# A change to a kernel

A Trainium2 kernel in raw Bass. Each change is traced through the code before it is run; then its result is given, and at the end why.

## The inputs

From the reference program:

~~~python
kernel_name = 'mk_flamingo_gated_d2_seqx_r8_62fad8'
~~~

The reference program's inputs, by name, type and shape:

~~~text
x: float32 [128, 64, 128]
ctx_1024: float32 [128, 64, 128]
mask_BxS2_bf0: bool [128, 64]
g_xattn: float32 [2]
g_ffn: float32 [2]
L0_xattn_Wq: float32 [128, 128]
L0_xattn_bq: float32 [128]
L0_xattn_Wk: float32 [128, 128]
L0_xattn_bk: float32 [128]
L0_xattn_Wv: float32 [128, 128]
L0_xattn_bv: float32 [128]
L0_xattn_Wo: float32 [128, 128]
L0_xattn_bo: float32 [128]
L0_ffn_W1: float32 [8, 128, 512]
L0_ffn_b1: float32 [8, 512]
L0_ffn_W2: float32 [8, 512, 128]
L0_ffn_b2: float32 [8, 128]
L0_ffn_Wr: float32 [128, 8]
L0_ffn_br: float32 [8]
L1_xattn_Wq: float32 [128, 128]
L1_xattn_bq: float32 [128]
L1_xattn_Wk: float32 [128, 128]
L1_xattn_bk: float32 [128]
L1_xattn_Wv: float32 [128, 128]
L1_xattn_bv: float32 [128]
L1_xattn_Wo: float32 [128, 128]
L1_xattn_bo: float32 [128]
L1_ffn_sim_matrix: float32 [128, 16]
L1_ffn_gates: float32 [16]
L1_ffn_q_proj: float32 [16, 128, 128]
L1_ffn_k_proj: float32 [16, 128, 128]
L1_ffn_v_proj: float32 [16, 128, 128]
L1_ffn_o_proj: float32 [16, 128, 128]
~~~

## The kernel

This version passes the check below. Parts that the changes do not touch are left out, as marked.

~~~python
from contextlib import ExitStack
import numpy as np
import concourse.bass as bass
from concourse import mybir
ALU = mybir.AluOpType
ACT = mybir.ActivationFunctionType
AX_X = mybir.AxisListType.X
F32 = mybir.dt.float32
F32R = mybir.dt.float32r
BF16 = mybir.dt.bfloat16
I32 = mybir.dt.int32
U32 = mybir.dt.uint32
U8 = mybir.dt.uint8
P = 128
SEQS, LEN, D = 128, 64, 128
N = SEQS * LEN
# ... lines 17 to 20 left out
E0, F0 = 8, 512
E1 = 16
FJ = F0 // P
RING0 = 6
# ... lines 25 to 29 left out
SLOTS = N // P + E0 - 1
WHOLE = SLOTS // RING0 - 1
REGION = N + (E0 + 2) * P
ROWW = 2 * D + 1
# ... lines 34 to 39 left out
class Steps:
    def __init__(self, eng, sem, unit, per_unit):
        self.eng, self.sem, self.unit, self.per_unit, self.n = eng, sem, unit, per_unit, 0
    def free(self, ins):
        self.n += 1
        ins.then_inc(self.sem, 1)
    def wait(self):
        self.eng.wait_ge(self.sem, self.unit * self.per_unit + self.n)
# ... lines 48 to 56 left out
def flamingo(nc, a, out):
    ctx = ExitStack()
    with ctx:
        ctx.enter_context(nc.allow_non_contiguous_dma("small constant loads"))
        def sb(name, shape, dt=F32):
            return ctx.enter_context(nc.sbuf_tensor(name, shape, dt))
        def bank(name):
            return ctx.enter_context(nc.psum_tensor(name, [P, 512], F32))
        def sem(name):
            return ctx.enter_context(nc.semaphore(name))
        sorted_in = nc.dram_tensor("sorted_in", (E0 * REGION, ROWW), F32, kind="Internal").ap()
        ctx_cols = nc.dram_tensor("ctx_cols", (UNITS * P, UNIT), F32, kind="Internal").ap()
        sorted_out = nc.dram_tensor("sorted_out", (SLOTS * P, D), F32, kind="Internal").ap()
# ... lines 70 to 134 left out
        on = sb("on", [P, 2, D])
# ... lines 136 to 160 left out
        placei = sb("placei", [P, UNITS, 2], I32)
        tiles = sb("tiles", [P, E0])
        tilesi = sb("tilesi", [P, E0], I32)
        tend = [sb(f"tend{k}", [P, E0 // 2 + E0]) for k in range(2)]
        at_slot = sb("at_slot", [P, 1])
        full = sb("full", [P, E0 - 1])
        moved = sb("moved", [P, E0 - 1])
        shifted = sb("shifted", [P, 1])
        slot_col = sb("slot_col", [P, 2])
        slot_table = sb("slot_table", [1, 2, SLOTS], I32)
        warm = sb("warm", [P, 2])
        padi = sb("padi", [P, E0], I32)
        zrow = sb("zrow", [P, ROWW])
        width = sb("width", [P, 2])
        dvar = sb("dvar", [P, 2])
        dnorm = sb("dnorm", [P, 2])
        nrm = sb("nrm", [P, 2])
        rnrm = sb("rnrm", [P, 2])
        gm = sb("gm", [P, 2, E1])
        fb = sb("fb", [P, 2, 2, E1])
        idle = sb("idle", [P, 2])
        gtop = sb("gtop", [P, 2])
        wg = [sb(f"wg{b}", [P, 2, E1]) for b in range(4)]
        smx = sb("smx", [P, 2])
        sd = sb("sd", [P, 2, LEN])
        pbd = sb("pbd", [P, 2, 2, LEN])
        srs = sb("srs", [P, 2])
        with ExitStack() as raw:
            proj_raw = raw.enter_context(nc.sbuf_tensor("proj_raw", [P, E1, 4, D], F32))
        proj_lo = sb("proj_lo", [P, E1, 4, D], F32R)
        with ExitStack() as first:
            def sb_first(name, shape):
                return first.enter_context(nc.sbuf_tensor(name, shape, F32))
            w1, w2 = (sb_first(n, [P, E0 * F0]) for n in ("w1", "w2"))
            xs = [sb_first(f"xs{b}", [P, ROWW]) for b in range(RING0)]
            xsT = [sb_first(f"xsT{b}", [P, P]) for b in range(2)]
# ... lines 197 to 203 stand in the diff
        hn_hi = [sb(f"hn_hi{b}", [P, UNIT], F32R) for b in range(2)]
        hn_lo = [sb(f"hn_lo{b}", [P, UNIT], F32R) for b in range(2)]
        qkv = [[sb(f"qkv{b}{t}", [P, 3, D]) for t in range(2)] for b in range(2)]
        scaled = [sb(f"scaled{b}", [P, 4 * D]) for b in range(SCALED)]
        sums = sb("sums", [P, 4, D])
        halves = sb("halves", [P, 2, 2, D])
        oall = sb("oall", [P, 2, D])
        qkT = sb("qkT", [P, 2, UNIT])
        pbT = sb("pbT", [P, UNIT])
        ohT = sb("ohT", [P, UNIT])
        oh_hi = sb("oh_hi", [P, UNIT], F32R)
        oh_lo = sb("oh_lo", [P, UNIT], F32R)
        res = [sb(f"res{b}", [P, 2, D]) for b in range(2)]
        m0 = bank("m0")
        m1 = bank("m1")
        s_bank = [bank(f"s_bank{j}") for j in range(QUADS)]
        tb = bank("tb")
        po = bank("po")
        entry_bank = (tb, po)
        part_bank = (s_bank[0:2], s_bank[2:4])
        names = ("vec_ln", "pool_ln", "xn_ready", "residual_ready",
                 "xc_in_psum", "xcT_ready", "qk_in_psum", "k_ready", "qk_ready", "keys_placed", "v_in_psum", "v_ready", "scores_in_psum",
                 "max_ready", "scores_ready", "exp_ready", "probT_in_psum", "probT_ready", "pv_in_psum",
                 "vec_rden", "heads_ready", "oT_in_psum", "oT_ready", "y_in_psum", "x_mid_ready", "pad_row_ready",
                 "pool_pad", "vec_ln2", "pool_ln2", "xn2_ready", "x1T_in_psum", "x1T_ready",
                 "logits_in_psum", "logits_ready", "exp8_ready")
        only = ({"exp8_ready"}, {"pad_row_ready", "pool_pad"})
        s = [{n: sem(f"{n}_{l}") for n in names if n not in only[1 - l]} for l in range(2)]
        rnames = ("router_steps", "onehot_ready", "rank_in_psum", "rank_steps", "pos_ready")
        route = {n: sem(n) for n in rnames}
        x_loaded = [[sem(f"x_loaded_{l}_{par}") for par in range(2)] for l in range(2)]
# ... lines 235 to 241 stand in the diff
        dense_added = sem("dense_added")
        upper_ready = sem("upper_ready")
        split_done = sem("split_done")
        fnames = ("nrm_steps", "nrm_ready", "gate_steps", "gate_logits", "wexp_ready", "w_ready",
                  "hn_lo_ready", "oh_lo_ready", "qk1_in_psum", "qk1_ready", "s1_in_psum",
                  "s1_ready", "p1_ready", "vec_s1", "vec_p1", "pn_ready", "pT_in_psum", "pT_ready", "o1_in_psum",
                  "o1_ready", "row_sums", "sum_steps", "res_ready")
        f = {n: sem(f"f_{n}") for n in fnames}
# ... lines 250 to 256 stand in the diff
                                          "y_in_psum", "vec_y", "y_ready")}
        def apart(eng):
            eng.sem_inc(passed, 1)
        block = ctx.enter_context(nc.Block())
        def exists(unit):
            return not isinstance(unit, int) or 0 <= unit < UNITS
        def wait(eng, semaphore, count):
            if not isinstance(count, int) or count > 0:
                eng.wait_ge(semaphore, count)
        def units(eng, body):
            for u in range(-2, 2):
                body(u, u % 2)
            with eng.Fori(1, UNITS // 2 - 2) as i:
                for par in range(2):
                    body(i * 2 + par, par)
            for u in range(UNITS - 4, UNITS + 2):
                body(u, u % 2)
        def upper_units(eng, body):
            for u in range(-5, UNITS + 2):
                body(u)
        def parts_until(u):
            return sum(E1 * exists(w) + 4 * exists(w - 1) for w in range(u))
        def part_no(u, kind, k):
            return parts_until(u) + (k if kind == "q" else E1 * exists(u) + k)
        def added_no(u, kind, k):
            before = sum((E1 - 1) * exists(w) + 3 * exists(w - 1) for w in range(u))
            return before + (k - 1 if kind == "q" else (E1 - 1) * exists(u) + k - 1)
        def bank_of(t, kind, k):
            if kind == "q":
                return entry_bank[t] if k < 2 else part_bank[t][k % 2]
            return part_bank[t][k % 2]
        def slots(eng, body, load=None, split=None, late=0):
            def pieces(i, n):
                if split and late <= n < late + 4:
                    split(i, n - late)
            for sl in range(-2, RING0):
                body(sl, sl % RING0, sl % 2, sl // RING0)
            for start, stop, loads, splits in ((1, 3, True, False), (3, 9, True, True), (9, WHOLE, False, True)):
                with eng.Fori(start, stop) as i:
                    for n in range(RING0):
                        if loads and load and n < 4:
                            load(i, n)
                        body(i * RING0 + n, n, n % 2, i)
                        if splits:
                            pieces(i, n)
            for sl in range(WHOLE * RING0, SLOTS):
                body(sl, sl % RING0, sl % 2, sl // RING0)
                if sl // RING0 == WHOLE:
                    pieces(WHOLE, sl % RING0)
        def flat(proj):
            return proj[:, :, :, :].rearrange("p e c n -> p (e c n)")
        def slot_exists(sl):
# ... lines 309 to 316 stand in the diff
        @block.sync
        def _(sp):
            def tokens(ap, u):
                return ap[bass.ds(u * UNIT, UNIT), :].rearrange("(t p) d -> p t d", p=P)
            def load_unit(v, par):
                sp.dma_start(xin[par][:, :, :], tokens(a["x"], v)).then_inc(x_loaded[0][par], 16)
                sp.dma_start(cin[par][:, :, :], tokens(a["ctx_1024"], v)).then_inc(ctx_loaded[0][par], 16)
            def place_keys(layer, v):
                q = s[layer]
                sp.wait_ge(q["k_ready"], v + 1)
                for r in range(4):
                    sp.dma_start(kx[r:P:4, r, :], kT[r:P:4, :]).then_inc(q["keys_placed"], 16)
            def store_context(v, par):
                sp.wait_ge(s[0]["xcT_ready"], v + 1)
                sp.dma_start(ctx_cols[bass.ds(v * P, P), :], xcT[par][:, 1, :]).then_inc(ctx_stored[par], 16)
            def load_expert(e):
                cols = slice(F0 * e, F0 * e + F0)
                sp.dma_start(w1[:, cols], a["L0_ffn_W1"][e]).then_inc(load["moe"], 16)
                sp.dma_start(w2[:, cols].rearrange("c (j n) -> c j n", n=D),
                             a["L0_ffn_W2"][e].rearrange("(j c) n -> c j n", c=P)).then_inc(load["moe"], 16)
            def body0(u, par):
                q = s[0]
                if exists(u + 3) and not (isinstance(u, int) and u < -1):
                    wait(sp, q["residual_ready"], u + 2)
                    wait(sp, q["xc_in_psum"], u + 2)
                    load_unit(u + 3, 1 - par)
                if exists(u + 2):
                    store_context(u + 2, par)
                    place_keys(0, u + 2)
                if isinstance(u, int):
                    if u == -1:
                        sp.dma_start(b2b[:, :], a["L0_ffn_b2"].rearrange("e n -> (e n)").partition_broadcast(P))\
# ... lines 349 to 359 stand in the diff
            sp.dma_start(wo[0][:, :], a["L0_xattn_Wo"]).then_inc(load["late"], 16)
            for l in range(2):
                sp.dma_start(bvcol[:, l:l + 1], a[f"L{l}_xattn_bv"].unsqueeze(1)).then_inc(load["late"], 16)
                sp.dma_start(bo_b[:, l, :], a[f"L{l}_xattn_bo"].partition_broadcast(P)).then_inc(load["late"], 16)
            for k, n in enumerate("qkvo"):
                sp.dma_start(wraw[:, k, :], a[f"L1_xattn_W{n}"]).then_inc(load["late"], 16)
            load_unit(1, 1)
            sp.dma_start(pad_u8[:, :], a["mask_BxS2_bf0"]).then_inc(load["pad"], 16)
            sp.dma_start(wr[:, :], a["L0_ffn_Wr"]).then_inc(load["late"], 16)
            sp.dma_start(brb[:, :], a["L0_ffn_br"].partition_broadcast(P)).then_inc(load["late"], 16)
# ... lines 370 to 376 stand in the diff
            def load_slot(sl, n, row):
# ... lines 378 to 395 stand in the diff
                    if v < 2:
                        sp.wait_ge(ctx_stored[par], 8 * UNITS)
                        sp.wait_ge(s[0]["v_in_psum"], UNITS)
                    else:
                        sp.wait_ge(s[1]["qk_in_psum"], v - 1)
                        sp.wait_ge(s[1]["v_in_psum"], v - 1)
                    sp.dma_start(xcT[par][:, 1, :], ctx_cols[P * v:P * v + P, :])\
                        .then_inc(ctx_loaded[1][par], 16)
            def store(v):
                if exists(v):
                    sp.wait_ge(f["res_ready"], v + 1)
                    sp.dma_start(tokens(out, v), res[v % 2][:, :, :]).then_inc(out_sem[v % 2], 16)
            def body1(u):
                load_context(u + 5)
                if exists(u + 3):
                    place_keys(1, u + 3)
                store(u - 2)
            upper_units(sp, body1)
            for par in range(2):
                sp.wait_ge(out_sem[par], 8 * UNITS)
        @block.gpsimd
        def _(g):
            done = Steps(g, setup["pool"], 0, 0)
            for t, v in ((ident[:, :], 0.0), (half_neg[:, :], -0.5), (minus[:, :], -1.0), (eps[:, :], EPS)):
                done.free(g.memset(t, v))
            done.wait()
            g.affine_select(out=ident[:, :], in_=ident[:, :], compare_op=ALU.not_equal, fill=1.0, base=0,
                            pattern=[[-1, P]], channel_multiplier=1).then_inc(setup["consts"], 1)
            for t, v in ((early_rows[:, :, 0:CHUNK], 1.0), (early_rows[:, :, CHUNK:LEN], 0.0),
                         (late_keys[:, :, 0:CHUNK], 0.0), (late_keys[:, :, CHUNK:LEN], MASKED / 32),
                         (vb[0][:, :, :, :, :], 0.0), (vb[1][:, :, :, :, :], 0.0), (onesf[:, :], 1.0),
                         (onesb[:, :], 1.0), (earlier[:, :], 1.0), (seen[:, 0, :], 0.0)):
                done.free(g.memset(t, v))
            done.wait()
            for v in vb:
                for h in range(2):
# ... lines 432 to 436 left out
            g.tensor_scalar(region0[:, :], iota[:, 0, 0:E0], float(REGION), None, ALU.mult)\
                .then_inc(setup["consts"], 1)
            def late_consts():
                for t, v in ((zrow[:, :], 0.0), (half_pos[:, :], 0.5), (width[:, :], float(D)),
# ... lines 441 to 444 left out
                g.wait_ge(load["pad"], 16)
# ... lines 446 to 450 left out
                g.iota(row_no[:, :], pattern=[[REGION, E0]], base=0, channel_multiplier=1,
                       allow_small_or_imprecise_dtypes=True).then_inc(setup["consts"], 1)
                g.wait_ge(setup["consts"], 3)
            def upper_consts():
# ... lines 455 to 457 left out
                for h in range(2):
                    rows = slice(LEN * h, LEN * h + LEN)
                    done(g.affine_select(out=causal[rows], in_=causal[rows], compare_op=ALU.is_ge, fill=MASKED,
                                         base=0, pattern=[[1, LEN]], channel_multiplier=-1))
                    done(g.affine_select(out=not_causal[rows], in_=not_causal[rows], compare_op=ALU.is_ge, fill=0.0,
                                         base=0, pattern=[[1, LEN]], channel_multiplier=-1))
            def gather(v):
                if exists(v):
# ... lines 466 to 469 left out
                    apart(g)
                    for t in range(2):
                        g.indirect_dma_start(
                            out=xin[par][:, t, :], out_offset=None, in_=sorted_out[:, :],
                            in_offset=bass.IndirectOffsetOnAxis(ap=placei[:, v, t:t + 1], axis=0),
                            bounds_check=SLOTS * P - 1, oob_is_err=True).then_inc(x_loaded[1][par], 16)
# ... lines 476 to 488 left out
            def deviation(sem, v, mean_var, var_eps, rstd_, shift_):
                step = Steps(g, sem, v, 4)
# ... lines 491 to 502 left out
                    g.wait_ge(setup["upper_steps"], 6)
                g.wait_ge(x_loaded[layer][par], (8 + 8 * layer) * (v - par + 2))
                wait(g, q["x_mid_ready"], v - 1)
                g.tensor_tensor(xb[par][:, :, :], xin[par][:, :, :], bcast(gbo[:, layer, :], 2, 1), ALU.add)\
                    .then_inc(q["residual_ready"], 1)
            def second_norm(layer, u):
                q = s[layer]
                g.wait_ge(q["vec_ln2"], 4 * u + 4)
                deviation(q["pool_ln2"], u, mvb, vareb, rstdb, shiftb)
            def apply_norm(v, par):
                g.wait_ge(s[0]["pool_ln"], 4 * v + 4)
                wait(g, s[0]["xc_in_psum"], v)
                apart(g)
                for t in range(2):
                    ins = g.tensor_scalar(xn[:, t, :], xin[par][:, t, :], rstd[:, t:t + 1],
                                          shift[:, 1, t:t + 1], ALU.mult, ALU.add)
                ins.then_inc(s[0]["xn_ready"], 1)
            def body0(u, par):
                if exists(u + 2):
                    norm(0, u + 2)
                    apply_norm(u + 2, par)
                if exists(u - 1):
                    second_norm(0, u - 1)
                if exists(u + 1):
                    residual(0, u + 1, 1 - par)
                if exists(u - 2):
                    g.wait_ge(route["pos_ready"], u - 1)
                    apart(g)
                    for t in range(2):
                        g.indirect_dma_start(
                            out=sorted_in[:, :],
                            out_offset=bass.IndirectOffsetOnAxis(ap=posi[par][:, t:t + 1], axis=0),
                            in_=xr[par][:, t, 0:ROWW], in_offset=None,
                            bounds_check=E0 * REGION - 1, oob_is_err=True).then_inc(scattered[par], 16)
                if isinstance(u, int) and u == 0:
                    upper_consts()
# ... lines 539 to 551 stand in the diff
                if slot_exists(sl + 2):
                    e = expert_of(g, sl + 2)
                    wait(g, b["hT_in_psum"], sl)
                    g.tensor_copy(w1_slot[(n + 2) % 3][:, :], w1[:, bass.ds(e * F0, F0)]).then_inc(b["w1_ready"], 1)
            def lower_proj(i, n):
                g.wait_ge(upper_ready, i * 4 + (n - 11))
                cols = bass.ds(i * (4 * SPLIT) + (n - 12) * SPLIT, SPLIT)
                g.tensor_tensor(flat(proj_lo)[:, cols], flat(proj_raw)[:, cols], flat(proj_hi)[:, cols], ALU.subtract)\
                    .then_inc(split_done, 1)
            slots(g, slot, split=lower_proj, late=1)
# ... lines 562 to 569 stand in the diff
            def hidden_length(v):
                if exists(v):
                    step = Steps(g, f["nrm_steps"], v, 2)
                    step(g.tensor_tensor(dvar[:, :], mvb[:, :, 1], width[:, :], ALU.mult))
                    step(g.tensor_tensor(dnorm[:, :], dvar[:, :], half_pos[:, 0:2], ALU.pow))
                    step.end()
                    g.tensor_tensor(nrm[:, :], dnorm[:, :], rstdb[:, :], ALU.mult).then_inc(f["nrm_ready"], 1)
            def lower_hidden(v):
                if exists(v):
                    g.wait_ge(s[1]["x1T_ready"], v + 1)
                    g.tensor_tensor(hn_lo[v % 2][:, :], hnT[:, :], hn_hi[v % 2][:, :], ALU.subtract)\
                        .then_inc(f["hn_lo_ready"], 1)
            def lower_heads(v):
                if exists(v):
                    g.wait_ge(f["o1_ready"], v + 1)
                    g.tensor_tensor(oh_lo[:, :], ohT[:, :], oh_hi[:, :], ALU.subtract).then_inc(f["oh_lo_ready"], 1)
            def add(u, kind, *ks):
                for k in ks:
                    add_part(u, kind, k)
            def add_part(u, kind, k):
                if exists(u if kind == "q" else u - 1):
                    m = added_no(u, kind, k)
                    g.wait_ge(dense_used[1], part_no(u, kind, k) + 1)
                    if k > 1:
                        g.wait_ge(dense_added, m)
                    if kind == "q":
                        into, cols = qkv[u % 2][1][:, :, :].rearrange("p c n -> p (c n)"), 3 * D
                    else:
                        into, cols = sums[:, :, :].rearrange("p g n -> p (g n)"), 4 * D
                    g.tensor_tensor(into, into, scaled[m % SCALED][:, 0:cols], ALU.add).then_inc(dense_added, 1)
            def body1(u):
                add(u, "q", 1, 2, 3)
                if exists(u + 3):
                    residual(1, u + 3, (u + 1) % 2)
                add(u, "q", 4, 5, 6, 7)
                if exists(u + 4):
# ... lines 606 to 619 left out
        def _(act):
            for k, n in enumerate(("L0_xattn_bq", "L0_xattn_bk", "L1_xattn_bq", "L1_xattn_bk")):
                act.dma_start(braw[:, k:k + 1], a[n].unsqueeze(1)).then_inc(load["first"], 16)
            act.dma_start(graw[:, 0:2], a["g_xattn"].partition_broadcast(P)).then_inc(load["scalar"], 16)
            act.dma_start(graw[:, 2:4], a["g_ffn"].partition_broadcast(P)).then_inc(load["scalar"], 16)
            act.dma_start(sgate[:, :], a["L1_ffn_gates"].partition_broadcast(P)).then_inc(load["scalar"], 16)
            act.wait_ge(load["scalar"], 48)
# ... lines 627 to 658 left out
            def copy_v(q, v, par):
                if exists(v):
                    act.wait_ge(q["v_in_psum"], v + 1)
                    wait(act, q["pv_in_psum"], 4 * v - 4)
                    for half in range(2):
                        rows = slice(64 * half, 64 * half + 64)
                        ins = act.activation(
                            vb[par][rows, :, :, half, 0:HD],
                            m0[rows, 0:256].rearrange("p (s r d) -> p s r d", s=4, r=8),
# ... lines 668 to 694 left out
                if exists(u):
                    act.wait_ge(q["probT_in_psum"], 4 * u + j + 1)
                    wait(act, q["pv_in_psum"], 4 * u + j - 1)
                    act.activation(pT[j % 2][:, :, :, :], tb[:, :].rearrange("p (r t n) -> p r t n", r=2, t=2),
                                   ACT.Copy).then_inc(q["probT_ready"], 1)
            def copy_oT(q, u):
                if exists(u):
                    act.wait_ge(q["oT_in_psum"], u + 1)
                    wait(act, q["y_in_psum"], u)
                    act.activation(oT[:, :, :], m0[:, 0:256].rearrange("p (t n) -> p t n", t=2), ACT.Copy)\
                        .then_inc(q["oT_ready"], 1)
            def small_exp(w):
                if exists(w):
                    act.wait_ge(s[0]["logits_ready"], w + 1)
                    act.activation(ex[:, :, 0:E0], lg[:, :, 0:E0], ACT.Exp).then_inc(s[0]["exp8_ready"], 1)
            def copy_x1T(w):
                if exists(w):
                    act.wait_ge(s[0]["x1T_in_psum"], w + 1)
                    act.activation(x1T[:, :, :], m0[:, 0:256].rearrange("p (t n) -> p t n", t=2), ACT.Copy)\
                        .then_inc(s[0]["x1T_ready"], 1)
            def body0(u, par):
                q = s[0]
                copy_oT(q, u - 1)
                copy_pT(q, u, 0)
                copy_pT(q, u, 1)
                small_exp(u - 2)
                copy_xcT(u + 2, par)
                apply_second_norm(0, u - 1, lambda t: xr[1 - par][:, t, 0:D], lambda t: xr[1 - par][:, t, D:2 * D])
                copy_pT(q, u, 2)
                exp_quad(q, u + 1, 0)
                keys(0, u + 2)
                copy_pT(q, u, 3)
                copy_x1T(u - 1)
                exp_quad(q, u + 1, 1)
                exp_quad(q, u + 1, 2)
                queries(0, u + 2)
# ... lines 731 to 737 stand in the diff
            act.wait_ge(routed["table"], 1)
            def slot(sl, n, par, rnd):
                if slot_exists(sl + 1):
                    e = expert_of(act, sl + 1)
                    act.wait_ge(b["hT_in_psum"], sl + 2)
                    wait(act, b["y_in_psum"], sl)
                    for j in range(FJ):
                        cols = slice(P * j, P * j + P)
# ... lines 746 to 752 stand in the diff
                    act.wait_ge(q["scores_ready"], 4 * v + SUBTRACTED.index(j) + 1)
                    wait(act, q["probT_in_psum"], 4 * v - 3 + j)
                    act.activation(prob[j][:, :, :, :].rearrange("p t r k -> p (t r k)"), s_bank[j][:, :],
                                   ACT.Exp, scale=SCALE).then_inc(q["exp_ready"], 1)
            def copy_hidden(v):
                if exists(v):
                    q = s[1]
                    act.wait_ge(q["x1T_in_psum"], v + 1)
                    act.activation(hn_hi[v % 2][:, :], m0[:, 0:256], ACT.Copy)
                    act.activation(hnT[:, :], m0[:, 0:256], ACT.Copy).then_inc(q["x1T_ready"], 1)
            def token_exp(v):
                if exists(v):
                    act.wait_ge(f["s1_ready"], v + 1)
                    for half in range(2):
                        rows = slice(64 * half, 64 * half + 64)
                        ins = act.activation(pbd[rows, :, half, :], sd[rows, :, :], ACT.Exp, scale=SCALE_H)
                    ins.then_inc(f["p1_ready"], 1)
            def token_weights(v):
                if exists(v):
                    act.wait_ge(f["pT_in_psum"], v + 1)
                    act.activation(pbT[:, :], m1[:, 0:256], ACT.Copy).then_inc(f["pT_ready"], 1)
            def token_heads(v):
                if exists(v):
                    act.wait_ge(f["o1_in_psum"], v + 1)
                    act.activation(oh_hi[:, :], m1[:, 0:256], ACT.Copy)
                    act.activation(ohT[:, :], m1[:, 0:256], ACT.Copy).then_inc(f["o1_ready"], 1)
            def gate_exp(v):
                if exists(v):
                    act.wait_ge(s[1]["logits_ready"], v + 1)
                    act.activation(ex[:, :, :], lg[:, :, :], ACT.Exp).then_inc(f["wexp_ready"], 1)
            def take(u, kind, *ks):
                for k in ks:
                    take_part(u, kind, k)
            def take_part(u, kind, k):
                v = u if kind == "q" else u - 1
                if exists(v):
# ... lines 789 to 799 left out
                    else:
                        for e in range(4):
                            cols = slice(D * e, D * e + D)
# ... lines 803 to 840 left out
        def _(v):
# ... lines 842 to 845 left out
            v.wait_ge(load["first"], 16 * 7)
# ... lines 847 to 879 left out
            def stats(sm, u, x, six, two):
# ... lines 881 to 883 left out
                apart(v)
# ... lines 885 to 887 left out
            def first_stats(layer, w, par):
                q = s[layer]
                if exists(w):
                    v.wait_ge(x_loaded[layer][par], (8 + 8 * layer) * (w - par + 2))
                    wait(v, q["xn_ready"], w)
                    apart(v)
                    stats(q["vec_ln"], w, xin[par], st6, mv)
            def second_stats(layer, u, x):
# ... lines 896 to 900 left out
                apart(v)
# ... lines 902 to 924 left out
            def router_logits(w):
                if exists(w):
# ... lines 927 to 930 left out
                    apart(v)
                    for t in range(2):
                        step.free(v.max(top[:, t, :], lg[:, t, 0:E0]))
            def router_choice(w):
                if exists(w):
                    v.wait_ge(route["router_steps"], ROUTER * w + 3)
                    apart(v)
# ... lines 938 to 963 left out
            def router_place(w, par):
                if exists(w):
                    v.tensor_scalar(xr[par][:, :, 2 * D], gate[:, :], tg[:, 2:3], None, ALU.mult)
                    v.wait_ge(route["rank_steps"], RANK * w + RANK)
                    v.tensor_copy(place[:, bass.ds(w, 1), :], posf[:, :].unsqueeze(1))
# ... lines 969 to 994 left out
            v.wait_ge(routed["count_in_psum"], 1)
            v.tensor_tensor(padi[:, :], m1[:, 0:E0], row_no[:, :], ALU.add).then_inc(routed["zero"], 1)
            step = Steps(v, routed["vector"], 0, 0)
            step(v.tensor_scalar(tilesi[:, :], m1[:, 0:E0], P / 2 - 0.5, 1.0 / P, ALU.add, ALU.mult))
            own = slice(E0 // 2, E0 // 2 + E0)
            step(v.tensor_copy(tend[0][:, own], tilesi[:, :]))
            step.free(v.tensor_copy(tiles[:, :], tilesi[:, :]))
            for k, d in enumerate((1, 2, 4)):
                src, dst = tend[k % 2], tend[1 - k % 2]
                step(v.tensor_tensor(dst[:, own], src[:, own], src[:, E0 // 2 - d:E0 // 2 + E0 - d], ALU.add))
            ends = tend[1]
            step.free(v.tensor_scalar(move[:, :], tiles[:, 0:E0 - 1], -float(P), float(REGION), ALU.mult, ALU.add))
            step(v.tensor_scalar(at_slot[:, :], ends[:, E0 // 2 + E0 - 1:E0 // 2 + E0], -1.0, slot_no[:, :],
                                 ALU.add, ALU.min))
            step.free(v.tensor_scalar(full[:, :], ends[:, E0 // 2:E0 // 2 + E0 - 1], at_slot[:, :], None, ALU.is_le))
            step(v.scalar_tensor_tensor(out=moved[:, :], in0=ends[:, E0 // 2:E0 // 2 + E0 - 1], scalar=at_slot[:, :],
                                        in1=move[:, :], op0=ALU.is_le, op1=ALU.mult))
            step(v.tensor_reduce(shifted[:, :], moved[:, :], AX_X, ALU.add))
            step.free(v.tensor_reduce(slot_col[:, 0:1], full[:, :], AX_X, ALU.add))
            step(v.tensor_scalar(slot_col[:, 1:2], at_slot[:, :], float(P), shifted[:, :], ALU.mult, ALU.add))
            v.wait_ge(setup["table_in_psum"], 1)
            v.tensor_copy(slot_table[:, :, :], m0[0:1, 0:2 * P].rearrange("p (k n) -> p k n", k=2)[:, :, 0:SLOTS])\
                .then_inc(routed["table"], 1)
            v.wait_ge(setup["similarity_steps"], 2)
            v.tensor_copy(simq[:, :], po[:, 256:256 + E1]).then_inc(setup["similarity_steps"], 1)
            v.wait_ge(routed["table"], 1)
            v.wait_ge(load["moe"], 16 * (2 * E0 + 1))
            places = Steps(v, routed["vector"], 0, 0)
            places.n = step.n
            def places_of(e):
                places(v.tensor_scalar(beyond[:, :, :], place[:, :, :], float(e * REGION), move[:, e - 1:e],
                                       ALU.is_ge, ALU.mult))
                places(v.tensor_tensor(placed[:, :, :], (placed if e > 1 else place)[:, :, :], beyond[:, :, :],
                                       ALU.subtract))
            def slot(sl, n, par, rnd):
                if slot_exists(sl + 2):
                    v.wait_ge(b["xT_in_psum"], sl + 3)
                    v.tensor_copy(xsT[par][:, :], m0[:, 0:P]).then_inc(b["xT_ready"], 1)
                if slot_exists(sl):
                    e = expert_of(v, sl)
# ... lines 1035 to 1042 stand in the diff
                if isinstance(sl, int) and sl == WHOLE * RING0:
                    places_of(E0 - 1)
                    v.tensor_copy(placei[:, :, :], placed[:, :, :]).then_inc(routed["moved"], 1)
            def upper_proj(i, n):
                if n == 0:
                    v.wait_ge(load["proj"], i * 64 + (-128))
                cols = bass.ds(i * (4 * SPLIT) + (n - 12) * SPLIT, SPLIT)
                v.tensor_copy(flat(proj_hi)[:, cols], flat(proj_raw)[:, cols]).then_inc(upper_ready, 1)
            slots(v, slot, split=upper_proj)
            similarity()
            GATE = 17
            def gate_norm(u, step):
                v.wait_ge(f["nrm_ready"], u + 1)
                step(v.tensor_scalar(rnrm[:, :], nrm[:, :], 1e-12, None, ALU.max))
                step.free(v.reciprocal(rnrm[:, :], rnrm[:, :]))
            def gate_logits(u, step):
                v.wait_ge(s[1]["logits_in_psum"], u + 1)
                step.wait()
                for t in range(2):
                    ins = v.scalar_tensor_tensor(out=lg[:, t, :], in0=m0[:, E1 * t:E1 * t + E1],
                                                 scalar=rnrm[:, t:t + 1], in1=sgate[:, :],
                                                 op0=ALU.mult, op1=ALU.subtract)
                ins.then_inc(f["gate_logits"], 1)
            def gate_top(u, step):
                v.wait_ge(f["gate_logits"], u + 1)
                apart(v)
                for t in range(2):
                    step.free(v.max(top[:, t, :], lg[:, t, :]))
                step.free(v.tensor_scalar(gm[:, :, :], lg[:, :, :], 0.0, None, ALU.is_gt))
            def gate_index(step):
                step.wait()
                apart(v)
                for t in range(2):
                    step.free(v.max_index(topi[:, t, :], top[:, t, :], lg[:, t, :]))
                step.free(v.tensor_scalar(idle[:, :], top[:, :, 0], 0.0, None, ALU.is_le))
                step.free(v.tensor_scalar(gtop[:, :], top[:, :, 0], 0.0, None, ALU.max))
# ... lines 1079 to 1129 left out
            def take_part(u, kind, k):
                w = u if kind == "q" else u - 1
                if exists(w):
# ... lines 1133 to 1145 left out
                    else:
                        if k == 0:
                            wait(v, f["res_ready"], w)
                        for e in range(4 * k, 4 * k + 4):
                            into, cols = halves[:, 0, e % 2, :], slice(D * (e % 4), D * (e % 4) + D)
# ... lines 1151 to 1225 left out
        def _(pe):
            pe.wait_ge(setup["consts"], 1)
            pe.wait_ge(load["first"], 16 * 7)
# ... lines 1229 to 1232 left out
            def upper_weights():
                pe.wait_ge(load["late"], 16 * 13)
# ... lines 1235 to 1284 left out
            def scores(layer, v, par):
                q = s[layer]
                if exists(v):
                    for j in range(QUADS):
                        wait(pe, q["exp_ready"], 4 * v - 3 + j)
                        quad = slice(32 * j, 32 * j + 32)
# ... lines 1291 to 1294 left out
            def head_products(q, v):
                if exists(v):
                    pe.wait_ge(q["qk_ready"], v + 1)
                    pe.wait_ge(q["keys_placed"], 64 * (v + 1))
                    for t in range(2):
                        for half in range(2):
                            own = slice(LEN * (2 * t + half), LEN * (2 * t + half) + LEN)
                            for j in range(QUADS):
                                quad = slice(32 * j, 32 * j + 32)
# ... lines 1304 to 1323 left out
            def weigh_values(q, u, par, j):
                if exists(u):
# ... lines 1326 to 1329 left out
                    apart(pe)
# ... lines 1331 to 1415 left out
            pe.matmul(m1[:, 0:E0], onesb[:, :], seen[:, 0, :], start=True, stop=True)\
                .then_inc(routed["count_in_psum"], 1)
# ... lines 1418 to 1423 left out
            pe.wait_ge(routed["vector"], 13)
# ... lines 1425 to 1427 left out
            pe.wait_ge(routed["table"], 1)
            pe.wait_ge(load["moe"], 16 * (2 * E0 + 1))
            def slot(sl, n, par, rnd):
                if slot_exists(sl + 1):
# ... lines 1432 to 1438 left out
                if slot_exists(sl + 2):
                    nx = (n + 2) % RING0
                    pe.wait_ge(slot_loaded[nx], 16 * (rnd + (n + 2) // RING0 + 1))
                    pe.transpose(m0[:, 0:P], xs[nx][:, D:2 * D], ident[:, :]).then_inc(b["xT_in_psum"], 1)
                if slot_exists(sl):
# ... lines 1444 to 1446 left out
                    for j in range(FJ):
                        ins = pe.matmul(po[:, 0:D], hT[par][:, P * j:P * j + P],
                                        w2[:, bass.ds((e * FJ + j) * D, D)], start=(j == 0), stop=(j == FJ - 1))
                    ins.then_inc(b["y_in_psum"], 1)
            slots(pe, slot)
            pe.wait_ge(b["y_ready"], SLOTS)
            def part(u, t, kind, k):
                v = u if kind == "q" else u - 1
                if exists(v):
# ... lines 1456 to 1483 left out
                    tile, bank = slice(P * t, P * t + P), bank_of(t, kind, k)
# ... lines 1485 to 1510 left out
            def token_scores(v):
                if exists(v):
                    since((v + 4, s[1]["k_ready"], v + 5))
                    pe.wait_ge(f["qk1_ready"], v + 1)
                    apart(pe)
                    for t in range(2):
                        for half in range(2):
                            seq = slice(LEN * (2 * t + half), LEN * (2 * t + half) + LEN)
# ... lines 1519 to 1582 left out
            def upper_scores(u):
                v = u + 2
                if exists(v):
# ... lines 1586 to 1589 left out
                    for t in range(2):
                        mask = mask_keys[v % 2][:, 2 * t:2 * t + 2, :].rearrange("p h q -> p (h q)")
                        for j in (0, 2, 1, 3):
                            keys = slice(LEN * (j // 2), LEN * (j // 2) + LEN)
# ... lines 1594 to 1695 left out
~~~

## The check

Each version is built for the chip and then run in the instruction-level simulator with its race detector on. The run must end, and the outputs must be finite and agree with the reference within bounds. A version can fail by a data race, a semaphore race, a deadlock, NaN or inf, wrong values, a read of memory that it has not written, or a refusal by the build. The simulator fills memory that was never written with NaN and refuses most reads of bytes that still belong to an earlier tile.

## Change 1, to the kernel above

~~~diff
--- before.py
+++ after.py
@@ -197,7 +197,7 @@
             w1_slot = [sb_first(f"w1_slot{b}", [P, F0]) for b in range(3)]
             hT = [sb_first(f"hT{b}", [P, F0]) for b in range(2)]
             yb = [sb_first(f"yb{b}", [P, D]) for b in range(2)]
-            yo = [sb_first(f"yo{b}", [P, D]) for b in range(2)]
+            yo = [sb_first(f"yo{b}", [P, D]) for b in range(3)]
         x3 = [sb(f"x3{b}", [P, 2, D]) for b in range(5)]
         hn = sb("hn", [P, 2, D])
         hnT = sb("hnT", [P, UNIT])
@@ -235,7 +235,7 @@
         ctx_loaded = [[sem(f"ctx_loaded_{l}_{par}") for par in range(2)] for l in range(2)]
         ctx_stored = [sem(f"ctx_stored_{par}") for par in range(2)]
         slot_loaded = [sem(f"slot_loaded_{n}") for n in range(RING0)]
-        stored = [sem(f"stored_{par}") for par in range(2)]
+        stored = [sem(f"stored_{k}") for k in range(3)]
         scattered = [sem(f"scattered_{par}") for par in range(2)]
         dense_filled = [sem(f"dense_filled_{t}") for t in range(2)]
         dense_used = [sem(f"dense_used_{t}") for t in range(2)]
@@ -250,7 +250,7 @@
         load = {n: sem(f"load_{n}") for n in ("first", "scalar", "late", "moe", "pad", "proj")}
         setup = {n: sem(f"setup_{n}") for n in ("pool", "consts", "zeroed", "scalar", "first_steps", "upper_steps",
                                                 "similarity_steps", "pad_in_psum", "pad_keys", "table_in_psum")}
-        routed = {n: sem(f"routed_{n}") for n in ("count_in_psum", "vector", "table", "padded", "padded_late", "zero", "moved")}
+        routed = {n: sem(f"routed_{n}") for n in ("count_in_psum", "vector", "table", "padded", "zero", "moved")}
         passed = sem("passed")
         out_sem = [sem(f"out_sem_{par}") for par in range(2)]
         b = {n: sem(f"moe_{n}") for n in ("w1_ready", "xT_in_psum", "xT_ready", "hT_in_psum", "hT_ready",
@@ -309,8 +309,8 @@
             return not isinstance(sl, int) or 0 <= sl < SLOTS
         def zero_rows(eng, experts):
             eng.wait_ge(routed["zero"], 1)
-            for e in experts:
-                row = eng.value_load(padi[0:1, e:e + 1], min_val=0, max_val=E0 * REGION - P)
+            rows = [eng.value_load(padi[0:1, e:e + 1], min_val=0, max_val=E0 * REGION - P) for e in experts]
+            for row in rows:
                 eng.dma_start(sorted_in[bass.ds(row, P), :], zrow[:, :]).then_inc(routed["padded"], 16)
         def expert_of(eng, sl):
             return eng.value_load(slot_table[0:1, 0, bass.ds(sl, 1)], min_val=0, max_val=E0 - 1)
@@ -349,11 +349,6 @@
                             .then_inc(load["moe"], 16)
                     for e in {0: (0,), 1: (1, 2), 28: (3,), 29: (4,), 30: (5,), 31: (6,), 32: (7,)}.get(u, ()):
                         load_expert(e)
-            def load_proj(i, n):
-                rows = bass.ds(i * 2 + (-2), 2)
-                sp.dma_start(proj_raw[:, rows, n, :],
-                             a[f"L1_ffn_{'qkvo'[n]}_proj"][rows].rearrange("e c n -> c e n"))\
-                    .then_inc(load["proj"], 16)
             load_unit(0, 0)
             for w, n in ((wraw0[:, 0, :], "q"), (wraw0[:, 1, :], "k"), (wv[0][:, :], "v")):
                 sp.dma_start(w, a[f"L0_xattn_W{n}"]).then_inc(load["first"], 16)
@@ -370,7 +365,7 @@
             sp.dma_start(simm[:, :], a["L1_ffn_sim_matrix"]).then_inc(load["late"], 16)
             sp.dma_start(b1_rows[:, :], a["L0_ffn_b1"].rearrange("e (j c) -> (e j) c", c=P)).then_inc(load["late"], 16)
             units(sp, body0)
-            zero_rows(sp, range(0, 3))
+            zero_rows(sp, range(0, 4))
             sp.wait_ge(routed["table"], 1)
             def row_of(sl):
                 return sp.value_load(slot_table[0:1, 1, bass.ds(sl, 1)], min_val=0, max_val=E0 * REGION - P)
@@ -378,18 +373,18 @@
                 sp.dma_start(xs[n][:, :], sorted_in[bass.ds(row, P), :]).then_inc(slot_loaded[n], 16)
             def slot(sl, n, par, rnd):
                 if slot_exists(sl):
+                    row = row_of(sl + RING0) if slot_exists(sl + RING0) else None
                     sp.wait_ge(b["y_ready"], sl + 1)
-                    sp.dma_start(sorted_out[bass.ds(sl * P, P), :], yo[par][:, :]).then_inc(stored[par], 16)
+                    sp.dma_start(sorted_out[bass.ds(sl * P, P), :], yo[n % 3][:, :]).then_inc(stored[n % 3], 16)
                     if slot_exists(sl + RING0):
-                        load_slot(sl + RING0, n, row_of(sl + RING0))
+                        load_slot(sl + RING0, n, row)
             rows = [row_of(sl) for sl in range(2)]
-            sp.wait_ge(routed["padded"], 16 * 6)
-            sp.wait_ge(routed["padded_late"], 16 * 2)
+            sp.wait_ge(routed["padded"], 16 * E0)
             for par in range(2):
                 sp.wait_ge(scattered[par], 16 * UNITS)
             for sl in range(RING0):
                 load_slot(sl, sl, rows[sl] if sl < 2 else row_of(sl))
-            slots(sp, slot, load=load_proj)
+            slots(sp, slot)
             def load_context(v):
                 if exists(v):
                     par = v % 2
@@ -539,13 +534,6 @@
                 if isinstance(u, int) and u == 1:
                     late_consts()
             units(g, body0)
-            g.wait_ge(routed["zero"], 1)
-            apart(g)
-            for e in range(6, E0):
-                g.indirect_dma_start(
-                    out=sorted_in[:, :], out_offset=bass.IndirectOffsetOnAxis(ap=padi[:, e:e + 1], axis=0),
-                    in_=zrow[:, :], in_offset=None, bounds_check=E0 * REGION - 1, oob_is_err=True)\
-                    .then_inc(routed["padded_late"], 16)
             g.wait_ge(routed["table"], 1)
             g.wait_ge(load["moe"], 16 * (2 * E0 + 1))
             def slot(sl, n, par, rnd):
@@ -562,8 +550,8 @@
             g.wait_ge(setup["similarity_steps"], 3)
             g.tensor_tensor(simn[:, :], simq[:, :], half_pos[:, :], ALU.pow).then_inc(setup["similarity_steps"], 1)
             g.wait_ge(routed["moved"], 1)
-            for par in range(2):
-                g.wait_ge(stored[par], 16 * ((SLOTS + 1 - par) // 2))
+            for k in range(3):
+                g.wait_ge(stored[k], 16 * ((SLOTS + 2 - k) // 3))
             def hidden_norm(v):
                 if exists(v):
                     second_norm(1, v)
@@ -731,7 +719,7 @@
                 copy_v(q, u + 2, par)
                 exp_quad(q, u + 1, 3)
             units(act, body0)
-            zero_rows(act, range(3, 6))
+            zero_rows(act, range(4, E0))
             act.wait_ge(setup["pad_in_psum"], 1)
             act.activation(pad_keys[:, :], tb[:, 0:SEQS], ACT.Copy).then_inc(setup["pad_keys"], 1)
             act.activation(warm[:, :], eps[:, :], ACT.Gelu)
@@ -746,7 +734,12 @@
                         ins = act.activation(hT[1 - par][:, cols], s_bank[1 - par][:, cols], ACT.Gelu,
                                              bias=b1_cols[:, bass.ds(e * FJ + j, 1)])
                     ins.then_inc(b["hT_ready"], 1)
-            slots(act, slot)
+            def load_proj(i, n):
+                rows = bass.ds(i * 2 + (-2), 2)
+                act.dma_start(proj_raw[:, rows, n, :],
+                             a[f"L1_ffn_{'qkvo'[n]}_proj"][rows].rearrange("e c n -> c e n"))\
+                    .then_inc(load["proj"], 16)
+            slots(act, slot, load=load_proj)
             def exp_bank(v, j):
                 if exists(v):
                     q = s[1]
@@ -1035,8 +1028,8 @@
                     v.wait_ge(b["y_in_psum"], sl + 1)
                     step = Steps(v, b["vec_y"], sl, 1)
                     step(v.tensor_tensor(yb[par][:, :], po[:, 0:D], b2b[:, bass.ds(e * D, D)], ALU.add))
-                    wait(v, stored[par], 8 * (sl - par))
-                    v.scalar_tensor_tensor(out=yo[par][:, :], in0=yb[par][:, :], scalar=xs[n][:, 2 * D:2 * D + 1],
+                    wait(v, stored[n % 3], rnd * 32 + 16 * (n // 3))
+                    v.scalar_tensor_tensor(out=yo[n % 3][:, :], in0=yb[par][:, :], scalar=xs[n][:, 2 * D:2 * D + 1],
                                            in1=xs[n][:, 0:D], op0=ALU.mult, op1=ALU.add).then_inc(b["y_ready"], 1)
                 if isinstance(sl, int) and 0 <= sl < RING0:
                     places_of(sl + 1)
~~~

### Trace

1. Hunks in order.
 - `yo`: 2 to 3 buffers of [P, D] F32.
 - `stored`: 2 to 3 semaphores.
 - `routed`: drops `padded_late`.
 - `zero_rows`: all `value_load`s come first, then the DMAs.
 - SP: `load_proj` removed; `zero_rows(sp, range(0, 4))`; the next row is read before the `y_ready` wait; stores use `yo[n % 3]`/`stored[n % 3]`; padding wait becomes `16 * E0`; `slots(sp, slot)` without loads.
 - GpSimd: the indirect padding of experts 6 and 7 goes, with a `routed["zero"]` wait and an `apart`; the final waits cover three `stored`.
 - Scalar: `zero_rows(act, range(4, E0))`; `load_proj` now issued here.
 - Vector: waits on `stored[n % 3]` and writes `yo[n % 3]`.

2. Sizes. SLOTS = 64 + 8 - 1 = 71, RING0 = 6, WHOLE = 11 - 1 = 10. `slots` runs -2..5 in Python, i = 1..9 in loops (slots 6..59), then 60..70. Since 6 is a multiple of 3, `n % 3` equals `sl % 3` in every section.

3. Does the Vector wait cover the right store? `rnd * 32 + 16 * (n // 3)` is 16·(2·rnd + n//3) = 16·(sl//3), the number of earlier users of that buffer.
 - sl = 0, 1, 2: count 0, skipped by `wait`.
 - sl = 3: rnd 0, n 3: 16, the store of slot 0.
 - sl = 6: 32, slots 0 and 3. sl = 32: rnd 5, n 2: 160, slots 2, 5, ..., 29 are ten stores.
 - sl = 70: rnd 11, n 4: 352 + 16 = 368, slots 1, 4, ..., 67 are 23 stores.
 The count is exact. In the loops `rnd` is the loop value `i`, and `n // 3` stays an integer.

4. Can two stores be in flight on one `stored` semaphore? The Trainium skill's DMA page warns that a shared semaphore's count can be filled by a later DMA's early engines. The store of slot sl waits for `b["y_ready"]` at sl + 1, and that increment comes from the `scalar_tensor_tensor` behind the wait for 16·(sl//3). So store sl is issued only after store sl - 3 has fully landed: one in flight per semaphore.

5. GpSimd's final wait, `16 * ((SLOTS + 2 - k) // 3)`: 73//3 = 24, 72//3 = 24, 71//3 = 23. Slots 0..69, 1..70 and 2..68 by threes number 24, 24 and 23. Every store into `sorted_out` has landed before `gather` reads it, and no wait asks for more than will arrive.

6. `yb[par]` remains at two buffers; is it overwritten early? Both its writer and its reader are on Vector. The write at sl + 2 lies beyond the `vec_y` Step of sl + 1 and the visible `y_in_psum` waits; the count of buffers there did not change. The new `yo` operand is a plain SBUF F32 tile of the same shape as before, legal for Vector and for a DMA.

7. Padding. SP writes experts 0..3 and Scalar 4..7, eight DMAs each adding 16: 128 = `16 * E0`. All of them are needed to reach 128, so the two queues' mixing cannot satisfy it early. `padi` is count + e·REGION + p, so `padi[0:1, e:e + 1]` is the first row and 128 rows follow, the same rows that the indirect DMA scattered to. REGION = 8192 + 1280 = 9472; for e = 7 the largest row is 66304 + 8192 = 74496, below 75776 - 128 = 75648. Routed rows lie below the count, so padding and scatters stay disjoint.

8. Are `padi` and `zrow` written before experts 6 and 7 are read by Scalar? `zero_rows` opens with `eng.wait_ge(routed["zero"], 1)`, incremented by the `tensor_tensor` that writes all of `padi`, E0 columns. `zrow` is set in `late_consts`, before the end wait on `setup["consts"]`. Vector's own wait before reading `row_no` is among omitted lines, but the whole `zrow` is the source that experts 3..5 already used on this queue. Hoisting the loads keeps four registers live; the builder's register limit is not printed. SP's loads are consumed before the slot loop.

9. Does GpSimd lose an order with the removed `zero` wait? Its next line waits for `routed["table"]`, which Vector raises after `zero`, so that wait implies the lost one. `apart` only increments `passed`; no printed line waits on it. No remaining line names `padded_late` or SP's `load_proj`.

10. The early row on SP: `slot_table` is written once, before `routed["table"]`, which SP has waited for. For sl = 64, sl + 6 = 70 exists; for 65 the row is None and the load is guarded by the same test. In the loops the greatest index is 59 + 6 = 65. `load_slot` still stands after the `y_ready` wait, so `xs[n]` is not refilled before its last read, in that Vector instruction.

11. `load_proj` on Scalar. Loads occur for i = 1..8, n = 0..3; `rows` starts at 0 for i = 1 and 14 for i = 8, covering all 16. Each adds 16, 64 per trip. Vector waits at i = 3 for 64, at i = 10 for 512. Scalar waits in its body only on `hT_in_psum` and `y_in_psum`; trip 8 needs slots far before Vector's trip 10, so no cycle.

12. Could the wait for 64 at i = 3 be met by increments of trip 2? Trips 1 and 2 share `load["proj"]` and nothing makes trip 2 wait for trip 1's landing, so by the skill's DMA page the count alone does not prove it. Correcting for what changed: SP's loads had that overlap too, paced by `y_ready`. Scalar's trip 2 at n = 0 follows its body of slot 11, which waits for `hT_in_psum` 13, hence is of similar pace. Vector's wait comes after slot 18. Trip 1 loads are issued near slot 6, some twelve slots earlier, and are 128 KiB each on 128 partitions. The exposure remains a small possibility, not one that this schedule plainly meets.

13. Who else holds `proj_raw` bytes? It is allocated under `raw`, which closes before `proj_lo` is allocated, so `proj_lo` lies on its bytes; GpSimd writes each piece of `proj_lo` behind its wait on `upper_ready` for Vector's copy of that piece. Those uses stay where they were. The issuing of plain DMAs by Scalar is HWDGE, as on SP.

14. Space and semaphores: `yo` adds 512 bytes per partition at the end of the `first` group; the total cannot be formed from the printed lines. Semaphores: one more `stored`, one less `padded_late`, net zero.

15. Weighing. No definite fault was found. The riskiest new access is the write of `yo[n % 3]` against an outstanding store, closed by `wait(v, stored[n % 3], rnd * 32 + 16 * (n // 3))`. Residual risks are the shared `load["proj"]` count, space and registers. The forecast is that the version passes.

Verdict before the run: it passes the check (chance of passing: 84 in 100).

### Result

The version failed with a semaphore race.

~~~text
SemaphoreRace: DVE (I-33621) waits for semaphore $228 load_proj >= 64, which can be met by Activation (I-6370) (incremented it to 16), Activation (I-6426) (incremented it to 32), Activation (I-6478) (incremented it to 48), Activation (I-6530) (incremented it to 64) and also by Activation (I-6478) (incremented it to 112), Activation (I-6530) (incremented it to 128), Activation (I-6687) (incremented it to 144), Activation (I-6743) (incremented it to 160): on hardware the wait may pass after either.
~~~

## Trying a fix

Step 12 found this fault and underrated it: in the message, 16 to 64 are trip 1 of `load_proj`, 112 and 128 trip 2, 144 and 160 trip 3. Scalar must see each trip land before issuing the next, since pacing by slots orders no completion.

~~~diff
--- before.py
+++ after.py
@@ -295,5 +295,5 @@
                 with eng.Fori(start, stop) as i:
                     for n in range(RING0):
-                        if loads and load and n < 4:
+                        if loads and load and n < 5:
                             load(i, n)
                         body(i * RING0 + n, n, n % 2, i)
@@ -736,4 +736,7 @@
                     ins.then_inc(b["hT_ready"], 1)
             def load_proj(i, n):
+                if n == 4:
+                    act.wait_ge(load["proj"], i * 64)
+                    return
                 rows = bass.ds(i * 2 + (-2), 2)
                 act.dma_start(proj_raw[:, rows, n, :],
~~~

At n = 4 of trip i exactly 64·i has been issued, so Scalar's own wait is unambiguous, and every later increment follows those that Vector's wait counts. The smallest count is 64 and the largest 512, so none is beyond reach. The plain loads wait for nothing, so no cycle forms. Only Scalar passes `load` to `slots`, so the wider test reaches no other engine. A fault hidden behind the first message remains possible. Chance of passing: 86 in 100.

The patched version passed the check.

The run confirms that no race on `load["proj"]` remains in the simulator; the patched version was not run on a chip. The wait at n = 4 cures the fault, and gives up the overlap of one trip's loads with the next and of Scalar's later work with a load that has not landed. "Scalar must see each trip land" is too strong as a rule: where the trips are written out in Python instead of looped, and enough semaphores are free, separate semaphores per trip would also make the count clear.

## Why change 1 failed

An increment that a wait did not count is safe if it is ordered after that wait or after the increments that it counted, and can race only if neither holds; Scalar's later loads had neither order. The Trainium skill's DMA page gives the hardware ground: early engine completions of a later DMA fill the count, so on a chip Vector could copy `proj_raw` bytes not yet landed. Before the change, waits on SP's stores likely protected these lines.

The trace in hindsight. Step 12 asked the right question and closed it wrongly: "The exposure remains a small possibility, not one that this schedule plainly meets." It argued from pace and transfer size, which order no completion, and overlooked trip 3.

Its claim "SP's loads had that overlap too, paced by `y_ready`" missed a wait on another semaphore. In the passing kernel the loads shared SP's queue with the stores. Before its i = 3 wait, Vector at slot 18 waited `stored[0]` for 8·18 = 144, which includes the store of slot 16, issued after all of trips 1 and 2. Both kinds of DMA span 128 partitions, so 16 engines each, and the DMA page says that an engine's semaphore write lands after every earlier write from that engine. That likely protected the count there.

On Scalar the loads stand on another queue, and Vector's wait for 32·3 = 96 on `stored[0]` at slot 18 says nothing of them. Step 15 carried "the shared `load["proj"]` count" as a residue instead of a finding.

To carry over. When DMAs that share one counting semaphore move to another issuing engine, look for the order that made an earlier group's count clear, including a wait on a different semaphore of the old queue. If no wait on any engine gives such an order any more, and the later increments follow neither the wait nor the increments that it counts, the threshold is ambiguous whatever the timing.
